# A change to a kernel

A Trainium2 kernel in Tile for eight cores. Each change is traced through the code before it is run; then its result is given, and at the end why.

## The inputs

From the reference program:

~~~python
kernel_name = 'mk_audio_tower_d1_tok_audfeat1024_r4_b59509'
~~~

The reference program's inputs, by name, type and shape, before any split over the cores:

~~~text
x: bfloat16 [64, 1, 750]
L0_tok_w1: bfloat16 [32, 1, 15]
L0_tok_b1: bfloat16 [32]
L0_tok_w2: bfloat16 [64, 32, 7]
L0_tok_b2: bfloat16 [64]
L0_tok_w3: bfloat16 [256, 64, 9]
L0_tok_b3: bfloat16 [256]
L0_tok_w4: bfloat16 [256, 8, 3]
L0_tok_b4: bfloat16 [256]
L0_tok_w5: bfloat16 [256, 256, 1]
L0_tok_b5: bfloat16 [256]
L0_tok_rope_freqs: bfloat16 [8]
L0_tok_norm_w: bfloat16 [256]
L0_attn_w_qkv: bfloat16 [256, 3072]
L0_attn_w_out: bfloat16 [1024, 256]
L0_attn_b_out: bfloat16 [256]
L0_attn_ln_gamma: bfloat16 [256]
L0_attn_ln_beta: bfloat16 [256]
L0_ffn_Wg: bfloat16 [256, 8]
L0_ffn_W1: bfloat16 [8, 256, 512]
L0_ffn_W2: bfloat16 [8, 512, 256]
~~~

## The kernel

This version passes the check below.

~~~python
import numpy as np
import ml_dtypes
import concourse.bass as bass
import concourse.tile as tile
from concourse import mybir
BF = mybir.dt.bfloat16
F32 = mybir.dt.float32
ACT = mybir.ActivationFunctionType
ALU = mybir.AluOpType
AX = mybir.AxisListType
CORES = ("core_a", "core_b", "hbm")
def input_shard_spec():
    return {"x": (CORES, None, None)}
def _consts():
    p = np.arange(128)
    gmask = (p[:, None] % 32) // 8 == np.arange(32)[None, :] // 8
    onehot = (p[:, None] % 16) // 2 == np.arange(8)[None, :]
    iota = np.tile(np.arange(8), (128, 1))
    sgn = np.tile(np.where(p % 2 == 0, 1, -1)[:, None], (1, 2))
    return np.concatenate([gmask, onehot, iota, sgn], 1).astype(ml_dtypes.bfloat16)
def kernel(tc, ins, outs):
    ET = mybir.EngineType
    with tc.manual_schedule(engines={ET.SP, ET.Activation, ET.DVE, ET.PE, ET.Pool}):
        _body(tc, ins, outs)
def _body(tc, ins, outs):
    nc = tc.nc
    V, S, G, T = nc.vector, nc.scalar, nc.gpsimd, nc.tensor
    out = outs[0]
    c1_d = nc.inline_tensor(_consts(), name="c1_d")
    def dap(name, offset, ap):
        return bass.AP(tensor=ins[name][:].tensor, offset=offset, ap=ap)
    def bc(ap, axis, n):
        a = [list(v) for v in ap.ap]
        a.insert(axis, [0, n])
        return bass.AP(tensor=ap.tensor, offset=ap.offset, ap=a)
    def bcol(ap):
        return bass.AP(tensor=ap.tensor, offset=ap.offset, ap=[list(ap.ap[0]), [0, 128]])
    with tc.sbuf_pool(name="sb", bufs=1) as sb:
        pools = []
        def push(name):
            pools.append(tc.psum_pool(name=name, bufs=1))
            pools.append(pools[-1].__enter__())
        def pop():
            pools.pop()
            pools.pop().__exit__(None, None, None)
        def t_(shape, dt, name):
            return sb.tile(shape, dt, name=name)
        def pt(name, dt=F32, bufs=4):
            return pools[-1].tile([128, 512 if dt == F32 else 1024], dt, name=name, tag="p", bufs=bufs)
        def pa(name, dt=F32, pool=1):
            return pools[pool].tile([128, 4, 512 if dt == F32 else 1024], dt, name=name, tag="A", bufs=1)
        def p8(name, dt=F32):
            return pt(name, dt, 8)
        fl = lambda x: x[:].rearrange("p a b -> p (a b)")
        f2 = lambda x: x.rearrange("p m n -> p (m n)")
        def warm(tile_, n):
            for o in range(0, n, tile_.shape[-1]):
                w = min(n - o, tile_.shape[-1])
                T.matmul(tile_[:, 0:w].rearrange("p (a n) -> p a n", n=128), lhsT=I, rhs=bc(I, 1, w // 128), start=True, stop=True, skip_group_check=True)
        frow = t_([128, 8], BF, "frow")
        xs = t_([8, 840], BF, "xs")
        w1p = t_([32, 64], BF, "w1p")
        w2n = t_([64, 32, 7], BF, "w2n")
        w3n = t_([128, 2, 64, 9], BF, "w3n")
        w3r = t_([128, 9, 64], BF, "w3r")
        w3a = [t_([128, 2, 128], BF, f"w3a{m}") for m in range(2)]
        w3b = [t_([128, 3, 128], BF, f"w3b{m}") for m in range(2)]
        z64 = t_([128, 64], BF, "z64")
        w4T = t_([128, 6, 128], BF, "w4T")
        w4n = t_([128, 2, 8, 3], BF, "w4n")
        w5n = t_([128, 2, 256], BF, "w5n")
        c1 = t_([128, 50], BF, "c1")
        sel = t_([128, 40], BF, "sel")
        pswap_t = t_([128, 128], BF, "pswap_t")
        masks = t_([128, 208], BF, "masks")
        vr = t_([128, 128], BF, "vr")
        vr2 = t_([128, 128], BF, "vr2")
        vr3 = t_([128, 128], BF, "vr3")
        brow1 = t_([128, 128], BF, "brow1")
        brow2 = t_([128, 128], BF, "brow2")
        vb = t_([128, 128], BF, "vb")
        nwp = t_([128, 2], BF, "nwp")
        gb = t_([128, 3, 2], BF, "gb")
        wg = t_([128, 2, 8], BF, "wg")
        wout = t_([128, 8, 256], BF, "wout")
        wqk = t_([128, 2, 2048], BF, "wqk")
        wvv = t_([128, 2, 1024], BF, "wvv")
        w1s = t_([128, 8, 2, 512], BF, "w1s")
        w2s = t_([128, 7, 4, 256], BF, "w2s")
        w2l = [t_([128, 2, 256], BF, f"w2l{i}") for i in range(2)]
        pswap, maskA, maskB = pswap_t[:], masks[:, 0:128], masks[:, 128:208]
        gmask, onehot, iota8, sgn = c1[:, 0:32], c1[:, 32:40], c1[0:40, 40:48], c1[:, 48:49]
        It = t_([128, 128], BF, "It")
        I = It[:]
        bmt = t_([128, 200], BF, "bmt")
        bm = bmt[:]
        onesA = t_([128, 128], BF, "onesA")
        onesB = t_([128, 128], BF, "onesB")
        onesN = t_([128, 128], BF, "onesN")
        one1 = t_([128, 32], BF, "one1")
        h2s = t_([128, 30, 8], BF, "h2s")
        h3p = t_([128, 2, 2, 7, 4], BF, "h3p")
        n1T = t_([128, 2, 2, 32], BF, "n1T")
        E = t_([128, 2, 8, 32], BF, "E")
        w2c = t_([128, 256], BF, "w2c")
        eps = t_([128, 4], F32, "eps")
        tc_ = t_([128, 2, 5, 8], F32, "tc_")
        ld, gd, ad = nc.sync.dma_start, G.dma_start, S.dma_start
        def vec_ld(q, v, i, nm_):
            q(out=v[2 * i:2 * i + 2, :], in_=dap(nm_, 0, [[128, 2], [1, 128]]))
        def row(v, r, n):
            return v[:], bc(I[:, r:r + 1], 2, n)[:, 0, :]
        S.preload_act_table_set("trig_and_small")
        V.memset(It[:], 1.0)
        V.memset(w1p[:], 0.0)
        V.memset(xs[:, 0:32], 0.0)
        V.memset(xs[:, 780:840], 0.0)
        V.memset(brow1[:], 0.0)
        V.memset(brow1[32:33, 0:96], -1.0e4)
        V.memset(brow1[64:65, 32:128], -1.0e4)
        V.memset(brow2[:], 0.0)
        V.memset(vr[:], 0.0)
        V.memset(vr3[:], 0.0)
        V.memset(vb[:], 0.0)
        wq = ins["L0_attn_w_qkv"]
        ld(out=frow[:], in_=dap("L0_tok_rope_freqs", 0, [[0, 128], [1, 8]]))
        ld(out=xs[:, 31:781], in_=ins["x"][:, 0, :])
        gd(out=w1p[:, 24:39], in_=ins["L0_tok_w1"][:, 0, :])
        ld(out=w3n[:], in_=ins["L0_tok_w3"][:, :, :].rearrange("(m p) c t -> p m c t", p=128))
        ld(out=brow1[0:1, :].rearrange("o (r c) -> o r c", r=4), in_=dap("L0_tok_b1", 0, [[0, 1], [0, 4], [1, 32]]))
        gd(out=w2n[:], in_=ins["L0_tok_w2"][:, :, :])
        G.affine_select(out=It[:], in_=It[:], pattern=[[-1, 128]], compare_op=ALU.is_equal, fill=0.0, base=0, channel_multiplier=1)
        gd(out=brow2[0:1, :].rearrange("o (r c) -> o r c", r=2), in_=dap("L0_tok_b2", 0, [[0, 1], [0, 2], [1, 64]]))
        vec_ld(gd, vr, 0, "L0_tok_norm_w")
        vec_ld(gd, vr3, 0, "L0_tok_b3")
        vec_ld(gd, vb, 0, "L0_tok_b4")
        ld(out=wqk[:, 0, 0:1024], in_=wq[0:128, 0:1024])
        V.memset(vr2[:], 0.0)
        ld(out=c1[:], in_=c1_d[:, :])
        ld(out=w4n[:], in_=ins["L0_tok_w4"][:, :, :].rearrange("(m p) c t -> p m c t", p=128))
        ld(out=wqk[:, 0, 1024:2048], in_=wq[0:128, 1024:2048])
        vec_ld(ld, vb, 1, "L0_tok_b5")
        ld(out=w5n[:], in_=ins["L0_tok_w5"][:, :, 0].rearrange("(m p) c -> p m c", p=128))
        ld(out=wout[:], in_=ins["L0_attn_w_out"][:, :].rearrange("(c p) n -> p c n", p=128))
        ld(out=wqk[:, 1], in_=wq[128:256, 0:2048])
        for i, nm_ in enumerate(("L0_attn_ln_gamma", "L0_attn_ln_beta", "L0_attn_b_out")):
            vec_ld(ld, vr2, i, nm_)
        ld(out=wg[:], in_=ins["L0_ffn_Wg"][:, :].rearrange("(k p) e -> p k e", p=128))
        ld(out=wvv[:], in_=wq[:, 2048:3072].rearrange("(k p) n -> p k n", p=128))
        for i in range(4):
            ld(out=w1s[:, 2 * i:2 * i + 2], in_=ins["L0_ffn_W1"][2 * i:2 * i + 2, :, :].rearrange("e (k p) n -> p e k n", p=128))
        for i, n in ((0, 2), (2, 2), (4, 2), (6, 1)):
            ld(out=w2s[:, i:i + n], in_=ins["L0_ffn_W2"][i:i + n, :, :].rearrange("e (k p) n -> p e k n", p=128))
        for i in range(2):
            ld(out=w2l[i][:], in_=ins["L0_ffn_W2"][7, 256 * i:256 * i + 256, :].rearrange("(k p) n -> p k n", p=128))
        xT = t_([128, 200], BF, "xT")
        w1T = t_([128, 128], BF, "w1T")
        V.memset(bm, 0.0)
        V.memset(bmt[0:1, :], 1.0)
        V.memset(bmt[32:33, 0:8], 1.0)
        V.memset(bmt[64:65, 192:200], 1.0)
        V.memset(xT[:], 0.0)
        V.memset(w1T[:], 0.0)
        for k in range(2):
            for t in range(5):
                V.memset(tc_[:, k, t, :], float(t / (2 * np.pi * (k + 1))))
        V.memset(z64[:], 0.0)
        V.memset(h3p[:], 0.0)
        zt = t_([128, 80], F32, "zt")
        zr = t_([128, 80], F32, "zr")
        sn = t_([128, 10, 8], F32, "sn")
        V.tensor_tensor(out=zt[:].rearrange("p (a f) -> p a f", f=8), in0=tc_[:].rearrange("p k t f -> p (k t) f"), in1=bc(frow[:], 1, 10), op=ALU.mult)
        V.tensor_scalar(out=zr[:], in0=zt[:], scalar1=12582912.0, scalar2=-12582912.0, op0=ALU.add, op1=ALU.add)
        V.tensor_tensor(out=zr[:], in0=zt[:], in1=zr[:], op=ALU.subtract)
        V.memset(w2c[:], 0.0)
        V.memset(h2s[:], 0.0)
        V.memset(w4T[:], 0.0)
        S.activation(out=sn[:].rearrange("p a f -> p (a f)"), in_=zr[:], func=ACT.Sin, scale=6.283185)
        S.preload_act_table_set("gelu_and_others")
        push("ps0")
        w3p = w3n[:, 0].rearrange("p c t -> p t c")
        w2p = w2n[:].rearrange("m c t -> m t c")
        w3f = w3r[:].rearrange("p t c -> p (t c)")
        pX = p8("pX", BF)
        for g in range(25):
            T.transpose(pX[0:39, 8 * g:8 * g + 8], xs[:, 32 * g:32 * g + 39], I[0:8, 0:8])
        V.tensor_copy(out=xT[0:39, :], in_=pX[0:39, 0:200])
        pW = p8("pW", BF)
        for j in range(4):
            T.transpose(pW[0:39, 32 * j:32 * j + 32], w1p[:, 24 - 8 * j:63 - 8 * j], I[0:32, 0:32])
        V.tensor_copy(out=w1T[0:39, :], in_=pW[0:39, 0:128])
        V.memset(n1T[:], 0.0)
        V.memset(E[:].rearrange("p h a n -> p (h a n)"), 0.0)
        G.tensor_copy(out=w3r[:], in_=w3n[:, 1].rearrange("p c t -> p t c"))
        sw = lambda x: x.rearrange("p (n two) -> p n two", two=2)
        for k in range(2):
            G.tensor_copy(out=sw(pswap)[:, :, k], in_=sw(I)[:, :, 1 - k])
        G.memset(masks[:], 0.0)
        G.tensor_copy(out=masks[0:4, 0:128].rearrange("p (r b) -> p r b", b=4), in_=bc(I[0:4, 0:4], 1, 32))
        G.tensor_scalar(out=masks[0:4, 128:208], in0=masks[0:4, 0:80], scalar1=-1.0, scalar2=1.0e30, op0=ALU.add, op1=ALU.mult)
        p1 = p8("p1")
        pB0 = [p8("pB0a", BF), p8("pB0b", BF)]
        pW2_ = p8("pW2_", BF)
        p2 = p8("p2")
        def t0(a, k):
            T.transpose(pB0[a // 2][64 * k:64 * k + 64, a % 2 * 128:a % 2 * 128 + 128], w3p[:, 2 * a + k, :], I)
        T.matmul(p1[:, 0:200], lhsT=brow1[:], rhs=bm, start=True, stop=False)
        T.matmul(p1[:, 0:200], lhsT=w1T[:], rhs=xT[:], start=False, stop=True)
        for k in range(7):
            o = 64 if k < 4 else 0
            T.transpose(pW2_[32 * (k % 4):32 * (k % 4) + 32, o:o + 64], w2p[:, k, :], I[0:64, 0:64])
        T.transpose(pW2_[96:128, 0:64], z64[0:64, 0:32], I[0:64, 0:64])
        V.tensor_copy(out=w2c[:, 64:192], in_=pW2_[:, 0:128])
        h1 = t_([128, 25, 8], BF, "h1")
        S.activation(out=fl(h1), in_=p1[:, 0:200], func=ACT.Gelu)
        for a in range(2):
            for k in range(2):
                t0(a, k)
        S.copy(out=fl(w3a[0]), in_=pB0[0][:, 0:256])
        T.matmul(p2[:, 0:184], lhsT=brow2[:], rhs=bm[:, 0:184], start=True, stop=False)
        for i, o in enumerate((128, 64, 0)):
            T.matmul(p2[:, 0:184], lhsT=w2c[:, o:o + 128], rhs=h1[:, i:i + 23, :].rearrange("p u b -> p (u b)"), start=False, stop=i == 2)
        S.activation(out=h2s[:, 4:27, :].rearrange("p u b -> p (u b)"), in_=p2[:, 0:184], func=ACT.Gelu)
        pN = p8("pN")
        T.matmul(pN[:, 0:2], lhsT=vr[:], rhs=I[:, 0:2], start=True, stop=True)
        for a in range(2, 4):
            for k in range(2):
                t0(a, k)
        T.transpose(pB0[1][0:64, 256:384], w3p[:, 8, :], I)
        T.transpose(pB0[1][64:128, 256:384], z64[:], I)
        S.copy(out=fl(w3b[0]), in_=pB0[1][:, 0:384])
        cf = t_([128, 10, 8], F32, "cf")
        cs = t_([128, 10], F32, "cs")
        cq = t_([128, 5], F32, "cq")
        nwq = t_([128, 2], F32, "nwq")
        nwf = t_([128, 2], F32, "nwf")
        cA = t_([128, 2, 2, 5, 4], BF, "cA")
        sB = t_([128, 2, 2, 5, 4], BF, "sB")
        pB1 = [p8("pB1a", BF), p8("pB1b", BF)]
        for a in range(4):
            T.transpose(pB1[a // 2][:, a % 2 * 128:a % 2 * 128 + 128], w3f[:, 128 * a:128 * a + 128], I)
        T.transpose(pB1[1][0:64, 256:384], w3f[:, 512:576], I)
        T.transpose(pB1[1][64:128, 256:384], z64[:], I)
        w4b = t_([128, 2, 3, 32], BF, "w4b")
        w4c = t_([128, 6, 32], BF, "w4c")
        for m in range(2):
            V.tensor_tensor(
                out=w4b[:, m].rearrange("p t (g i) -> p t g i", i=8), in0=bc(w4n[:, m].rearrange("p c t -> p t c"), 2, 4),
                in1=bc(gmask.rearrange("p (g i) -> p g i", i=8), 1, 3), op=ALU.mult)
        V.tensor_tensor(out=cf[:], in0=sn[:], in1=bc(onehot, 1, 10), op=ALU.mult)
        V.transpose(w4c[:].rearrange("p a n -> p (a n)"), w4b[:].rearrange("p m t n -> p (m t n)"))
        V.tensor_reduce(out=cs[:], in_=cf[:], axis=AX.X, op=ALU.add)
        V.tensor_copy(out=nwf[:], in_=pN[:, 0:2])
        V.scalar_tensor_tensor(out=cq[:], in0=cs[:, 5:10], scalar=-2.0, in1=cs[:, 5:10], op0=ALU.mult, op1=ALU.mult)
        V.tensor_copy(out=nwp[:], in_=nwf[:])
        V.tensor_scalar(out=cq[:], in0=cq[:], scalar1=1.0, scalar2=None, op0=ALU.add)
        def w4_out(q):
            V.tensor_copy(out=w4T[32 * q:32 * q + 32, :, 32 * q:32 * q + 32], in_=w4c[32 * q:32 * q + 32, :, :])
        V.tensor_copy(out=fl(w3a[1]), in_=pB1[0][:, 0:256])
        V.tensor_copy(out=fl(w3b[1]), in_=pB1[1][:, 0:384])
        w4_out(0)
        w4_out(1)
        w4_out(2)
        w4_out(3)
        w5T = t_([128, 2, 256], BF, "w5T")
        pB3 = [p8(f"pB3{k}", BF) for k in range(2)]
        def t5(k, copy):
            for m in range(2):
                T.transpose(pB3[k][:, m * 128:m * 128 + 128], w5n[:, m, 128 * k:128 * k + 128], I)
            copy(out=w5T[:, k, :], in_=pB3[k][:, 0:256])
        p3 = p8("p3")
        p4 = p8("p4")
        pN2 = p8("pN2")
        h2v = h2s[:].rearrange("p q (h b) -> p q h b", h=2)
        for m in range(2):
            T.matmul(p3[:, 40 * m:40 * m + 40], *row(vr3, m, 40), start=m == 0, stop=False, skip_group_check=True)
        T.matmul(pN2[:, 0:2], lhsT=pswap, rhs=nwp[:], start=True, stop=True)
        for m in range(2):
            if m:
                warm(p4, 128)
            o = p3[:, 40 * m:40 * m + 40].rearrange("p (h v b) -> p h v b", h=2, v=5)
            for a in range(4):
                r = h2v[:, 2 * a:2 * a + 21:5, :, :].rearrange("p q h b -> p h q b")
                T.matmul(o, lhsT=(w3a, w3b)[a // 2][m][:, a % 2, :], rhs=r, start=False, stop=False, skip_group_check=True)
            r = h2v[:, 8:29:5, :, :].rearrange("p q h b -> p h q b")
            T.matmul(o, lhsT=w3b[m][:, 2, :], rhs=r, start=False, stop=True, skip_group_check=True)
        h3f = h3p[:].rearrange("p m h v b -> p m h (v b)")
        S.activation(out=h3f[:, :, :, 4:24], in_=p3[:, 0:80].rearrange("p (m h n) -> p m h n", m=2, h=2), func=ACT.Gelu)
        t5(0, S.copy)
        ex4 = lambda a: bc(bc(a, 2, 4), 1, 2)
        t5(1, V.tensor_copy)
        V.tensor_scalar(out=nwq[:], in0=pN2[:, 0:2], scalar1=sgn, scalar2=None, op0=ALU.mult)
        for m in range(2):
            V.tensor_scalar(out=cA[:, m], in0=ex4(cq[:]), scalar1=nwf[:, m:m + 1], scalar2=None, op0=ALU.mult)
        for m in range(2):
            V.tensor_scalar(out=sB[:, m], in0=ex4(cs[:, 0:5]), scalar1=nwq[:, m:m + 1], scalar2=None, op0=ALU.mult)
        cAf = cA[:].rearrange("p m h t b -> p (m h t b)")
        sBf = sB[:].rearrange("p m h t b -> p (m h t b)")
        G.memset(onesA[:], 1.0 / 256)
        G.memset(onesB[:], 1.0e-5 / 256)
        G.memset(onesN[:], -1.0 / 256)
        for i, v in enumerate((1.0e-13, 1.0e-8, 1.0e-6, 1.0e-5)):
            G.memset(eps[:, i:i + 1], v)
        G.memset(one1[:], 1.0)
        G.memset(sel[:], 0.0)
        for g in range(4):
            h = g % 2
            G.tensor_copy(out=sel[32 * g:32 * g + 20, 20 * h:20 * h + 20], in_=I[32 * g:32 * g + 20, 32 * g:32 * g + 20])
        wt = [wout[:]]
        for n in (128, 64, 32, 16):
            nx = t_([128, 8, n], F32, f"wt{n}")
            G.tensor_tensor(out=nx[:], in0=wt[-1][:, :, 0:n], in1=wt[-1][:, :, n:2 * n], op=ALU.add)
            wt.append(nx[:])
        for m in range(2):
            T.matmul(p4[:, 40 * m:40 * m + 40], *row(vb, m, 40), start=m == 0, stop=False, skip_group_check=True)
        for m in range(2):
            o = p4[:, 40 * m:40 * m + 40]
            for k in range(3):
                T.matmul(o.rearrange("p (h n) -> p h n", h=2), lhsT=w4T[:, 3 * m + k, :], rhs=h3f[:, m, :, 4 * k:4 * k + 20], start=False, stop=k == 2, skip_group_check=True)
        h4 = t_([128, 2, 40], BF, "h4")
        S.activation(out=fl(h4), in_=p4[:, 0:80], func=ACT.Gelu)
        p5 = p8("p5")
        warm(p5, 384)
        for m in range(2):
            T.matmul(p5[:, 40 * m:40 * m + 40], *row(vb, 2 + m, 40), start=m == 0, stop=False, skip_group_check=True)
        for m in range(2):
            o = p5[:, 40 * m:40 * m + 40]
            for k in range(2):
                T.matmul(o, lhsT=w5T[:, k, 128 * m:128 * m + 128], rhs=h4[:, k, :], start=False, stop=k == 1, skip_group_check=True)
        h5 = t_([128, 2, 40], BF, "h5")
        S.activation(out=f2(h5[:]), in_=p5[:, 0:80], func=ACT.Gelu)
        S.preload_act_table_set("natural_log_exp_and_others")
        pop()
        push("psA")
        push("ps1")
        hA = t_([128, 2, 40], BF, "hA")
        hB = t_([128, 2, 40], BF, "hB")
        sq5 = t_([128, 2, 40], BF, "sq5")
        sqc = t_([128, 2, 40], BF, "sqc")
        cenb = t_([128, 2, 40], BF, "cenb")
        ms = t_([128, 8], F32, "ms")
        wbn = t_([128, 8], BF, "wbn")
        V.tensor_tensor(out=f2(hA[:]), in0=f2(h5[:]), in1=cAf, op=ALU.mult)
        V.tensor_tensor(out=f2(hB[:]), in0=f2(h5[:]), in1=sBf, op=ALU.mult)
        V.tensor_tensor(out=f2(sq5[:]), in0=f2(h5[:]), in1=f2(h5[:]), op=ALU.mult)
        pq = [pt("pq0"), pt("pq1")]
        pH = pt("pH")
        pS2 = pt("pS2")
        pS = pa("pS")[:, 0, :]
        warm(pH, 512)
        cenp = pH[:, 0:80].rearrange("p (m n) -> p m n", m=2)
        hup = pS2[:, 120:200].rearrange("p (m n) -> p m n", m=2)
        for i, (st, hx) in enumerate(((I, hA), (pswap, hB))):
            T.matmul(cenp, lhsT=st, rhs=hx[:], start=i == 0, stop=False)
            for k in range(2):
                T.matmul(cenp, lhsT=onesN[:], rhs=bc(hx[:, k, :], 1, 2), start=False, stop=i == 1 and k == 1)
        V.tensor_copy(out=f2(cenb[:]), in_=pH[:, 0:80])
        V.tensor_tensor(out=f2(sqc[:]), in0=f2(cenb[:]), in1=f2(cenb[:]), op=ALU.mult)
        for m in range(2):
            T.matmul(pS[:, 0:40], lhsT=onesB[:], rhs=sq5[:, m, :], start=m == 0, stop=False)
        def proj(b, cs_):
            for c in cs_:
                for w in range(2):
                    col = 1024 * w + 128 * (4 * b + c)
                    for k in range(2):
                        T.matmul(pq[b][:, (2 * c + w) * 40:(2 * c + w) * 40 + 40], lhsT=wqk[:, k, col:col + 128], rhs=cenb[:, k, :], start=k == 0, stop=k == 1)
        proj(0, range(2))
        for m in range(2):
            T.matmul(pS[:, 0:40], lhsT=onesA[:], rhs=sqc[:, m, :], start=False, stop=m == 1)
        proj(0, range(2, 4))
        proj(1, range(4))
        for m in range(2):
            T.matmul(pS2[:, 40:80], lhsT=onesA[:], rhs=sq5[:, m, :], start=m == 0, stop=m == 1)
        T.matmul(pS2[:, 104:110], lhsT=vr2[:], rhs=I[:, 0:6], start=True, stop=True)
        T.matmul(hup, lhsT=I, rhs=hA[:], start=True, stop=False)
        T.matmul(hup, lhsT=pswap, rhs=hB[:], start=False, stop=True)
        g1 = t_([128, 40], F32, "g1")
        r1 = t_([128, 40], F32, "r1")
        S.activation(out=g1[:], in_=pS[:, 0:40], func=ACT.Ln, bias=eps[:, 0:1])
        qk = t_([128, 8, 2, 40], BF, "qk")
        pqv = [p[:, 0:320].rearrange("p (c w n) -> p c w n", w=2, n=40) for p in pq]
        S.copy(out=qk[:, 0:4, 0, :], in_=pqv[0][:, :, 0, :])
        S.activation(out=g1[:], in_=g1[:], func=ACT.Exp, scale=-0.5)
        S.copy(out=qk[:, 4:8, 0, :], in_=pqv[1][:, :, 0, :])
        S.activation(out=r1[:], in_=pS2[:, 40:80], func=ACT.Ln, bias=eps[:, 1:2])
        S.activation(out=r1[:], in_=r1[:], func=ACT.Exp, scale=-0.5)
        dg = t_([128, 2, 128], BF, "dg")
        gng = t_([128, 2], BF, "gng")
        for b in range(2):
            V.tensor_tensor(out=qk[:, 4 * b:4 * b + 4, 1, :], in0=pqv[b][:, :, 1, :], in1=bc(g1[:], 1, 4), op=ALU.mult)
        V.tensor_tensor(out=n1T[:, :, :, 0:20], in0=cenb[:].rearrange("p m (h n) -> p m h n", h=2), in1=bc(g1[:].rearrange("p (h n) -> p h n", h=2), 1, 2), op=ALU.mult)
        V.tensor_copy(out=gb[:].rearrange("p a b -> p (a b)"), in_=pS2[:, 104:110])
        g1c = t_([128, 1], F32, "g1c")
        gj = t_([128, 40], F32, "gj")
        V.scalar_tensor_tensor(out=gj[:], in0=g1[:], scalar=float(32 ** -0.5), in1=sel[:], op0=ALU.mult, op1=ALU.mult, accum_out=g1c[:])
        btc = t_([128, 2], F32, "btc")
        hr = t_([128, 2, 40], F32, "hr")
        hcr = t_([128, 2, 40], F32, "hcr")
        hrb = t_([128, 2, 40], F32, "hrb")
        hrc = t_([128, 2, 40], F32, "hrc")
        pS4 = pa("pS4")
        for j in range(4):
            T.matmul(pS4[:, j, 0:80], lhsT=maskA, rhs=maskB, start=True, stop=False, skip_group_check=True)
        for c in range(8):
            c2i, x = c // 2, c % 2
            for half in range(2):
                g = 2 * x + half
                for j in range(4):
                    T.matmul(
                        pS4[32 * g:32 * g + 20, j, 20 * c2i:20 * c2i + 20],
                        lhsT=qk[32 * j:32 * j + 32, c, 0, 20 * half:20 * half + 20],
                        rhs=qk[32 * j:32 * j + 32, c, 1, 20 * half:20 * half + 20],
                        start=False, stop=True, skip_group_check=True, tile_position=(32 * j, 32 * g),
                    )
        wv = wvv[:].rearrange("p k (c x n) -> p k c x n", c=4, x=2)
        pV = pt("pV")
        for x in range(2):
            for k in range(2):
                T.matmul(pV[64 * x:64 * x + 64, :], lhsT=n1T[:, k].rearrange("p h n -> p (h n)"), rhs=wv[:, k, :, x, :], start=k == 0, stop=k == 1)
        for m in range(2):
            T.matmul(pS2[:, 112:113], lhsT=onesA[:], rhs=gb[:, 1, m:m + 1], start=False, stop=m == 1, skip_group_check=True)
        pD = pt("pD")
        warm(pD, 2048)
        S4v = pS4[:, :, 0:80].rearrange("p j (c n) -> p j c n", c=4)
        mx = t_([128, 2, 4, 2], F32, "mx")
        sc = t_([128, 2, 8, 20], F32, "sc")
        PT = t_([128, 2, 8, 32], BF, "PT")
        vs = [t_([128, 256], BF, f"vs{hf}") for hf in range(2)]
        sh = lambda hf: S4v[:, :, 2 * hf:2 * hf + 2, :]
        for hf in range(2):
            V.tensor_reduce(out=mx[:, hf], in_=sh(hf), axis=AX.X, op=ALU.max)
        for hf in range(2):
            V.tensor_tensor(out=sc[:, hf].rearrange("p (j c) n -> p j c n", j=4), in0=sh(hf), in1=bc(mx[:, hf], 3, 20), op=ALU.subtract)
            S.activation(out=E[:, hf, :, 0:20], in_=sc[:, hf], func=ACT.Exp, scale=g1c[:, 0:1])
        for hf in range(2):
            S.copy(out=vs[hf][:], in_=pV[:, 256 * hf:256 * hf + 256])
        V.tensor_tensor(out=hcr[:], in0=cenp, in1=bc(r1[:], 1, 2), op=ALU.mult)
        V.tensor_tensor(out=hr[:], in0=hup, in1=bc(r1[:], 1, 2), op=ALU.mult)
        V.tensor_tensor(out=btc[:], in0=gb[:, 1, :], in1=bc(pS2[:, 112:113], 1, 2)[:, :, 0], op=ALU.subtract)
        for hf in range(2):
            V.transpose(PT[:, hf].rearrange("p a n -> p (a n)"), E[:, hf].rearrange("p a n -> p (a n)"))
        V.tensor_reduce(out=ms[:], in_=wt[-1], axis=AX.X, op=ALU.add)
        V.tensor_scalar(out=wbn[:], in0=ms[:], scalar1=-1.0 / 256, scalar2=None, op0=ALU.mult)
        G.tensor_tensor(out=hrc[:], in0=hcr[:], in1=bc(btc[:], 2, 40), op=ALU.add)
        G.tensor_tensor(out=hrb[:], in0=hr[:], in1=bc(gb[:, 1, :], 2, 40), op=ALU.add)
        pop()
        push("psB")
        pO = [pa("pO0"), pa("pO1", pool=3)]
        rec = [t_([128, 4, 40], F32, f"rec{hf}") for hf in range(2)]
        oT = [t_([128, 4, 40], BF, f"oT{hf}") for hf in range(2)]
        for hf in range(2):
            for j in range(4):
                for g in range(4):
                    T.matmul(
                        pO[hf][32 * j:32 * j + 32, g, 0:40].rearrange("p (c n) -> p c n", c=2),
                        lhsT=one1[32 * g:32 * g + 20, :], rhs=PT[32 * g:32 * g + 20, hf, 2 * j:2 * j + 2, 0:20],
                        start=True, stop=True, skip_group_check=True, tile_position=(32 * g, 32 * j),
                    )
            for j in range(4):
                for g in range(4):
                    for c in range(2):
                        T.matmul(
                            pO[hf][32 * j:32 * j + 32, g, 40 + 20 * c:60 + 20 * c],
                            lhsT=vs[hf][32 * g:32 * g + 20, 128 * c + 32 * j:128 * c + 32 * j + 32], rhs=PT[32 * g:32 * g + 20, hf, 2 * j + c, 0:20],
                            start=True, stop=True, skip_group_check=True, tile_position=(32 * g, 32 * j),
                        )
        for hf in range(2):
            S.activation(out=rec[hf][:], in_=pO[hf][:, :, 0:40], func=ACT.Ln)
            S.activation(out=rec[hf][:], in_=rec[hf][:], func=ACT.Exp, scale=-1.0)
            V.tensor_tensor(out=oT[hf][:], in0=pO[hf][:, :, 40:80], in1=rec[hf][:], op=ALU.mult)
        for m in range(2):
            V.tensor_scalar(out=dg[:, m, :], in0=I, scalar1=gb[:, 0, m:m + 1], scalar2=None, op0=ALU.mult)
        V.tensor_scalar(out=gng[:], in0=gb[:, 0, :], scalar1=-1.0 / 256, scalar2=None, op0=ALU.mult)
        pW2 = pa("pW2")[:, 0, :]
        oTv = [o[:].rearrange("p (x h) (c n) -> p x h c n", x=2, c=2) for o in oT]
        aov = pW2[:, 0:80].rearrange("p (m n) -> p m n", m=2)
        for m in range(2):
            T.matmul(pW2[:, 40 * m:40 * m + 40], *row(vr2, 4 + m, 40), start=m == 0, stop=False, skip_group_check=True)
        for m in range(2):
            T.matmul(aov, lhsT=bcol(gb[:, 2, m:m + 1]), rhs=bc(onesN[:, 0:40], 1, 2), start=False, stop=False, skip_group_check=True)
        for c in range(8):
            r = oTv[c // 4][:, c % 2, :, (c // 2) % 2, :]
            T.matmul(pW2[:, 0:80].rearrange("p (m h n) -> p m h n", m=2, h=2), lhsT=bcol(wbn[:, c:c + 1]), rhs=bc(r, 1, 2), start=False, stop=False, skip_group_check=True)
            for m in range(2):
                o = pW2[:, 40 * m:40 * m + 40]
                T.matmul(o.rearrange("p (h n) -> p h n", h=2), lhsT=wout[:, c, 128 * m:128 * m + 128], rhs=r, start=False, stop=c == 7, skip_group_check=True)
        warm(pO[1][:, 3, 128:512], 512)
        sqa = t_([128, 2, 40], BF, "sqa")
        aob = t_([128, 2, 40], BF, "aob")
        S.activation(out=f2(sqa[:]), in_=pW2[:, 0:80], func=ACT.Square)
        V.tensor_copy(out=f2(aob[:]), in_=pW2[:, 0:80])
        pop()
        push("ps2")
        pT_ = pt("pT_")
        pT2 = pt("pT2")
        for m in range(2):
            T.matmul(pT_[:, 0:40], lhsT=onesA[:], rhs=sqa[:, m, :], start=m == 0, stop=m == 1)
        t1c = pT2[:, 0:80].rearrange("p (m n) -> p m n", m=2)
        for m in range(2):
            T.matmul(t1c, lhsT=bcol(gng[:, m:m + 1]), rhs=bc(aob[:, m, :], 1, 2), start=m == 0, stop=False, skip_group_check=True)
        for m in range(2):
            T.matmul(t1c[:, m, :], lhsT=dg[:, m, :], rhs=aob[:, m, :], start=False, stop=True, skip_group_check=True)
        g2 = t_([128, 40], F32, "g2")
        S.activation(out=g2[:], in_=pT_[:, 0:40], func=ACT.Ln, bias=eps[:, 2:3])
        S.activation(out=g2[:], in_=g2[:], func=ACT.Exp, scale=-0.5)
        t1 = t_([128, 2, 40], F32, "t1")
        V.tensor_tensor(out=t1[:], in0=aov, in1=bc(gb[:, 0, :], 2, 40), op=ALU.mult)
        h2c = t_([128, 2, 40], F32, "h2c")
        n2 = t_([128, 2, 40], BF, "n2")
        V.tensor_tensor(out=h2c[:], in0=t1c, in1=bc(g2[:], 1, 2), op=ALU.mult)
        V.tensor_tensor(out=f2(n2[:]), in0=f2(h2c[:]), in1=f2(hrc[:]), op=ALU.add)
        sq2 = t_([128, 2, 40], BF, "sq2")
        V.tensor_tensor(out=f2(sq2[:]), in0=f2(n2[:]), in1=f2(n2[:]), op=ALU.mult)
        h2r = t_([128, 2, 40], F32, "h2r")
        h2b = t_([128, 2, 40], BF, "h2b")
        G.tensor_tensor(out=h2r[:], in0=t1[:], in1=bc(g2[:], 1, 2), op=ALU.mult)
        for m in range(2):
            perm = lambda x: x.rearrange("p (h t b) -> p h t b", h=2, t=5)
            G.tensor_tensor(out=h2b[:, m, :].rearrange("p (h b t) -> p h t b", h=2, b=4), in0=perm(h2r[:, m, :]), in1=perm(hrb[:, m, :]), op=ALU.add)
        warm(pT_, 1024)
        pR = pt("pR")
        for k in range(2):
            T.matmul(pR[0:40, 0:8], lhsT=n2[:, k, :], rhs=wg[:, k, :], start=k == 0, stop=k == 1)
        cbs = t_([128, 8, 40], BF, "cbs")
        hE = [t_([128, 2, 4, 40], BF, f"hE{b}") for b in range(4)]
        hQ = [t_([128, 2, 4, 40], BF, f"hQ{b}") for b in range(4)]
        hbt = lambda x: x.rearrange("p (h t b) -> p h b t", h=2, t=5)
        flat = lambda x: x[:].rearrange("p e c n -> p (e c n)")
        pEA = pa("pEA")
        pU = pt("pU")
        pE = [pEA[:, 1, :], pt("pE1"), pt("pE2"), pEA[:, 2, :]]
        pC = pt("pC")
        pRes = pt("pRes")
        def w1_mm(b):
            for ei in range(2):
                for hc in range(4):
                    o = pE[b][:, 160 * ei + 40 * hc:160 * ei + 40 * hc + 40].rearrange("p (h b t) -> p h b t", h=2, b=4)
                    for k in range(2):
                        T.matmul(o, lhsT=w1s[:, 2 * b + ei, k, 128 * hc:128 * hc + 128], rhs=hbt(n2[:, k, :]), start=k == 0, stop=k == 1)
        def relu(b):
            S.activation(out=flat(hE[b]), in_=pE[b][:, 0:320], func=ACT.Relu)
        def sq(b):
            V.tensor_tensor(out=flat(hQ[b]), in0=flat(hE[b]), in1=flat(hE[b]), op=ALU.mult)
        def comb(e, n=2):
            q4 = hQ[e // 2][:, e % 2:e % 2 + n]
            V.tensor_tensor(out=q4, in0=q4, in1=bc(cbs[:, e:e + n, :], 2, 4), op=ALU.mult)
        lg = t_([40, 8], F32, "lg")
        lgm = t_([40, 8], F32, "lgm")
        m8 = t_([40, 8], F32, "m8")
        i8 = t_([40, 8], mybir.dt.uint32, "i8")
        em2 = t_([40, 2, 8], F32, "em2")
        em = t_([40, 8], F32, "em")
        ex = t_([40, 8], F32, "ex")
        zs = t_([40, 4], F32, "zs")
        g3 = t_([40, 3], F32, "g3")
        cb = t_([128, 8], BF, "cb")
        h2T = t_([40, 256], F32, "h2T")
        V.memset(cb[:], 0.0)
        for m in range(2):
            T.matmul(pU[0:40, 0:1], lhsT=sq2[:, m, :], rhs=onesA[:, 0:1], start=m == 0, stop=m == 1)
        for b in range(3):
            w1_mm(b)
        S.activation(out=g3[:, 0:1], in_=pU[0:40, 0:1], func=ACT.Ln, bias=eps[0:40, 3:4])
        S.activation(out=g3[:, 1:2], in_=g3[:, 0:1], func=ACT.Exp, scale=-0.5)
        V.tensor_copy(out=lg[:], in_=pR[0:40, 0:8])
        V.max(out=m8[:], in_=lg[:])
        V.max_index(out=i8[:], in_max=m8[:], in_values=lg[:])
        V.tensor_scalar(out=lgm[:], in0=lg[:], scalar1=m8[:, 0:1], scalar2=None, op0=ALU.subtract)
        V.tensor_tensor(out=em2[:], in0=bc(i8[:, 0:2], 2, 8), in1=bc(iota8, 1, 2), op=ALU.is_equal)
        V.tensor_tensor(out=em[:], in0=em2[:, 0, :], in1=em2[:, 1, :], op=ALU.max)
        S.activation(out=ex[:], in_=lgm[:], func=ACT.Exp, scale=g3[:, 1:2], accum_out=zs[:, 0:1])
        V.scalar_tensor_tensor(out=cb[0:40, :], in0=em[:], scalar=1.0, in1=ex[:], op0=ALU.mult, op1=ALU.mult, accum_out=zs[:, 1:2])
        relu(0)
        for e in range(8):
            T.matmul(pC[:, 40 * e:40 * e + 40].rearrange("p (h b t) -> p h b t", h=2, b=4), lhsT=bcol(cb[:, e:e + 1]), rhs=hbt(I[:, 0:40]), start=True, stop=True)
        w1_mm(3)
        for m in range(2):
            T.matmul(pRes[0:40, 128 * m:128 * m + 128], lhsT=h2b[:, m, :], rhs=I, start=True, stop=True)
        relu(1)
        S.copy(out=cbs[:].rearrange("p e n -> p (e n)"), in_=pC[:, 0:320])
        relu(2)
        relu(3)
        S.activation(out=flat(hQ[3]), in_=flat(hE[3]), func=ACT.Square)
        S.activation(out=g3[:, 2:3], in_=g3[:, 0:1], func=ACT.Exp, scale=-1.0)
        S.copy(out=h2T[:], in_=pRes[0:40, 0:256])
        sq(0)
        G.tensor_tensor(out=flat(hQ[1]), in0=flat(hE[1]), in1=flat(hE[1]), op=ALU.mult)
        comb(0)
        sq(2)
        comb(2)
        comb(4)
        comb(6)
        V.scalar_tensor_tensor(out=zs[:, 2:3], in0=zs[:, 0:1], scalar=1.0e-8, in1=zs[:, 1:2], op0=ALU.mult, op1=ALU.add)
        V.reciprocal(out=zs[:, 3:4], in_=zs[:, 2:3])
        V.tensor_tensor(out=zs[:, 3:4], in0=zs[:, 3:4], in1=g3[:, 2:3], op=ALU.mult)
        pAcc = pt("pAcc")
        acc = pAcc[:, 0:80].rearrange("p (m n) -> p m n", m=2)
        for e in range(7):
            for m in range(2):
                for hc in range(4):
                    T.matmul(acc[:, m, :], lhsT=w2s[:, e, hc, 128 * m:128 * m + 128], rhs=hQ[e // 2][:, e % 2, hc, :], start=e == 0 and m == 0 and hc == 0, stop=e == 6 and hc == 3, skip_group_check=True)
        yb = t_([128, 2, 40], BF, "yb")
        S.copy(out=f2(yb[:]), in_=pAcc[:, 0:80])
        pF = [pt("pF0"), pt("pF1")]
        mine = t_([40, 256], BF, "mine")
        def wide(m, w, hcs, start, stop):
            for hc in hcs:
                T.matmul(pF[m][0:40, 0:128], lhsT=hQ[3][:, w[0], hc, :], rhs=w[1](hc)[:, 128 * m:128 * m + 128], start=start and hc == hcs[0], stop=stop and hc == hcs[-1])
        e7 = (1, lambda hc: w2l[hc // 2][:, hc % 2, :])
        for h in range(2):
            for m in range(2):
                wide(m, e7, range(2 * h, 2 * h + 2), h == 0, False)
        for m in range(2):
            T.matmul(pF[m][0:40, 0:128], lhsT=yb[:, m, :], rhs=I, start=False, stop=True)
        for m in range(2):
            V.scalar_tensor_tensor(out=mine[:, 128 * m:128 * m + 128], in0=pF[m][0:40, 0:128], scalar=zs[:, 3:4], in1=h2T[:, 128 * m:128 * m + 128], op0=ALU.mult, op1=ALU.add)
        every = t_([40, 8, 256], BF, "every")
        with tc.collective(replica_groups=[list(range(8))], shared_outs=[every[:]], sems=1) as cc:
            (recv,) = cc.sems
            cc.remote_dma_broadcast_einops(every[:], mine[:], remote_sem=recv, repeat="R p f -> S p R f")
            cc.wait_inc(recv, 16, acquire=[every[:]])
        ov = out[:, :, :].rearrange("(r b) t f -> (b t) r f", r=8)
        nc.sync.dma_start(out=ov, in_=every[:])
        pop()
        pop()
~~~

## The check

Each version is built for the chip and then run in the instruction-level simulator with its race detector on. The run must end, and the outputs must be finite and agree with the reference within bounds. A version can fail by a data race, a semaphore race, a deadlock, NaN or inf, wrong values, a read of memory that it has not written, or a refusal by the build. The simulator fills memory that was never written with NaN and refuses most reads of bytes that still belong to an earlier tile. Tile gives a tile its slot at its first write; tiles of one tag take their slots in the order in which the code first writes them, while other ready work may be reordered; a deadlock over slots is found when the kernel is built. The race detector takes semaphore waits and drains, with what follows from them, as order. Queue order serves between TensorE's matmuls and transposes, except in the row-tile case below; on another engine it does not order a compute instruction's write after an earlier compute instruction's read, whatever the distance. It also counts as data races, when nothing orders them, two engines on one PSUM bank and 32-partition quadrant, reads included; two matmuls from different row tiles of one tiling mode into one bank and quadrant; and two Pool instructions in which different Q7 cores both read or both write the same 16 partitions, the cores being counted from each operand's start partition. A wait on an engine's compute instruction covers its earlier compute instructions. Most reads of SBUF or PSUM bytes last written under another tensor's name are refused, padding included.

## Change 1, to the kernel above

~~~diff
--- before.py
+++ after.py
@@ -530,7 +530,7 @@
         pU = pt("pU")
         pE = [pEA[:, 1, :], pt("pE1"), pt("pE2"), pEA[:, 2, :]]
         pC = pt("pC")
-        pRes = pt("pRes")
+        pRb = pt("pRb")
         def w1_mm(b):
             for ei in range(2):
                 for hc in range(4):
@@ -554,7 +554,9 @@
         zs = t_([40, 4], F32, "zs")
         g3 = t_([40, 3], F32, "g3")
         cb = t_([128, 8], BF, "cb")
-        h2T = t_([40, 256], F32, "h2T")
+        rw = t_([128, 1], BF, "rw")
+        rb = t_([128, 40], BF, "rb")
+        V.memset(rw[:], 0.0)
         V.memset(cb[:], 0.0)
         for m in range(2):
             T.matmul(pU[0:40, 0:1], lhsT=sq2[:, m, :], rhs=onesA[:, 0:1], start=m == 0, stop=m == 1)
@@ -574,25 +576,25 @@
         for e in range(8):
             T.matmul(pC[:, 40 * e:40 * e + 40].rearrange("p (h b t) -> p h b t", h=2, b=4), lhsT=bcol(cb[:, e:e + 1]), rhs=hbt(I[:, 0:40]), start=True, stop=True)
         w1_mm(3)
-        for m in range(2):
-            T.matmul(pRes[0:40, 128 * m:128 * m + 128], lhsT=h2b[:, m, :], rhs=I, start=True, stop=True)
+        S.activation(out=g3[:, 2:3], in_=g3[:, 0:1], func=ACT.Exp, scale=-1.0)
         relu(1)
         S.copy(out=cbs[:].rearrange("p e n -> p (e n)"), in_=pC[:, 0:320])
         relu(2)
         relu(3)
+        V.scalar_tensor_tensor(out=zs[:, 2:3], in0=zs[:, 0:1], scalar=1.0e-8, in1=zs[:, 1:2], op0=ALU.mult, op1=ALU.add)
+        V.reciprocal(out=zs[:, 3:4], in_=zs[:, 2:3])
+        sq(0)
+        V.tensor_tensor(out=rw[0:40, :], in0=zs[:, 3:4], in1=g3[:, 2:3], op=ALU.mult)
+        T.matmul(pRb[:, 0:40].rearrange("p (h b t) -> p h b t", h=2, b=4), lhsT=bcol(rw[:]), rhs=hbt(I[:, 0:40]), start=True, stop=True)
+        S.copy(out=rb[:], in_=pRb[:, 0:40])
         S.activation(out=flat(hQ[3]), in_=flat(hE[3]), func=ACT.Square)
-        S.activation(out=g3[:, 2:3], in_=g3[:, 0:1], func=ACT.Exp, scale=-1.0)
-        S.copy(out=h2T[:], in_=pRes[0:40, 0:256])
-        sq(0)
         G.tensor_tensor(out=flat(hQ[1]), in0=flat(hE[1]), in1=flat(hE[1]), op=ALU.mult)
         comb(0)
         sq(2)
         comb(2)
         comb(4)
         comb(6)
-        V.scalar_tensor_tensor(out=zs[:, 2:3], in0=zs[:, 0:1], scalar=1.0e-8, in1=zs[:, 1:2], op0=ALU.mult, op1=ALU.add)
-        V.reciprocal(out=zs[:, 3:4], in_=zs[:, 2:3])
-        V.tensor_tensor(out=zs[:, 3:4], in0=zs[:, 3:4], in1=g3[:, 2:3], op=ALU.mult)
+        V.tensor_tensor(out=hQ[3][:, 1], in0=hQ[3][:, 1], in1=bc(rb[:], 1, 4), op=ALU.mult)
         pAcc = pt("pAcc")
         acc = pAcc[:, 0:80].rearrange("p (m n) -> p m n", m=2)
         for e in range(7):
@@ -600,20 +602,22 @@
                 for hc in range(4):
                     T.matmul(acc[:, m, :], lhsT=w2s[:, e, hc, 128 * m:128 * m + 128], rhs=hQ[e // 2][:, e % 2, hc, :], start=e == 0 and m == 0 and hc == 0, stop=e == 6 and hc == 3, skip_group_check=True)
         yb = t_([128, 2, 40], BF, "yb")
-        S.copy(out=f2(yb[:]), in_=pAcc[:, 0:80])
+        V.tensor_tensor(out=yb[:], in0=acc, in1=bc(rb[:], 1, 2), op=ALU.mult)
         pF = [pt("pF0"), pt("pF1")]
         mine = t_([40, 256], BF, "mine")
         def wide(m, w, hcs, start, stop):
             for hc in hcs:
                 T.matmul(pF[m][0:40, 0:128], lhsT=hQ[3][:, w[0], hc, :], rhs=w[1](hc)[:, 128 * m:128 * m + 128], start=start and hc == hcs[0], stop=stop and hc == hcs[-1])
         e7 = (1, lambda hc: w2l[hc // 2][:, hc % 2, :])
-        for h in range(2):
-            for m in range(2):
-                wide(m, e7, range(2 * h, 2 * h + 2), h == 0, False)
-        for m in range(2):
-            T.matmul(pF[m][0:40, 0:128], lhsT=yb[:, m, :], rhs=I, start=False, stop=True)
-        for m in range(2):
-            V.scalar_tensor_tensor(out=mine[:, 128 * m:128 * m + 128], in0=pF[m][0:40, 0:128], scalar=zs[:, 3:4], in1=h2T[:, 128 * m:128 * m + 128], op0=ALU.mult, op1=ALU.add)
+        for m in range(2):
+            T.matmul(pF[m][0:40, 0:128], lhsT=h2b[:, m, :], rhs=I, start=True, stop=False)
+            wide(m, e7, range(2), False, False)
+        for m in range(2):
+            T.matmul(pF[m][0:40, 0:128], lhsT=yb[:, m, :], rhs=I, start=False, stop=False)
+        for m in range(2):
+            wide(m, e7, range(2, 4), False, True)
+        S.copy(out=mine[:, 0:128], in_=pF[0][0:40, 0:128])
+        V.tensor_copy(out=mine[:, 128:256], in_=pF[1][0:40, 0:128])
         every = t_([40, 8, 256], BF, "every")
         with tc.collective(replica_groups=[list(range(8))], shared_outs=[every[:]], sems=1) as cc:
             (recv,) = cc.sems
~~~

### Trace

1. The diff, hunk by hunk.
 - `pRes` becomes `pRb`: the same pool `ps2`, tag "p" (4 banks).
 - `h2T` (fp32 [40,256]) goes. `rw` (BF [128,1]) and `rb` (BF [128,40]) come, with `V.memset(rw[:], 0.0)`.
 - The two `pRes` transposes go. The `g3[:, 2:3]` Exp moves ahead of `relu(1)`. The `zs` chain and `sq(0)` move ahead of the combs. `rw`, a matmul into `pRb` and `S.copy(out=rb…)` are new. `hQ[3][:, 1]` is scaled by `rb`.
 - `yb` is now a DVE multiply of `acc` by `rb`.
 - `pF[m]` opens with `h2b` against `I`, then takes e7 hc 0-1, `yb`, and e7 hc 2-3. `mine` is written half by ScalarE and half by VectorE.

2. Slots of tag "p". First writes on PE run `pT_`, `pT2`, `pR`, `pU`, `pE1`, `pE2`, `pC`, `pRb`, `pAcc`, `pF0`, `pF1`. With four slots, `pE1` and `pE2` follow `pT_` and `pT2`, `pC` follows `pR`, `pRb` follows `pU`, `pAcc` follows `pE1`, `pF0` follows `pC`, and `pF1` follows `pE2`. The last reader of `pU` is the Ln into `g3[:, 0:1]`, which needs only the `pU` matmuls. `pE1` frees at `relu(1)`, `pE2` at `relu(2)`, and `pC` at the `cbs` copy. All three precede `S.copy(out=rb…)` on ScalarE, so none of these releases depends on `pRb`.

3. Does the new loop PE → ACT → PE close a cycle? PE reaches the `pRb` matmul after `w1_mm(3)` and waits for `rw`. VectorE reaches `rw` through `zs[:, 2:3]`, the reciprocal and `sq(0)`. These need `zs[:, 0:1]` from the `ex` activation, `zs[:, 1:2]` from the `cb` instruction, `hE[0]` from `relu(0)`, and `g3[:, 2:3]`. All of the ScalarE sources stand ahead of the `rb` copy, and the Exp for `g3[:, 2:3]` needs only `g3[:, 0:1]`. `relu(1)` to `relu(3)` wait for `w1_mm`, and the `cbs` copy waits for the `pC` matmuls; all of those precede `pRb` on PE. `comb(0)` needs `cbs` and comes after `rw` on VectorE. Every edge points backward in the listing, so there is no cycle.

4. Are all 128 rows of `rw` written before the matmul reads them? `lhsT=bcol(rw[:])` reads [128 rows, step 0 × 128]. The memset covers 128 rows, and the DVE write replaces rows 0 to 39 with [40,1] operands `zs[:, 3:4]` and `g3[:, 2:3]`. Rows 40-127 are 0, and they meet zeros of `I[:, 0:40]`. The output therefore fills columns 0-39 of all 128 partitions, which is exactly what `S.copy(out=rb[:], in_=pRb[:, 0:40])` reads. No stale byte is read.

5. Token order. `n2` columns are in (h t b) order, from the `p3` view "(h v b)". `lg`, `zs` and `g3` have `n2` columns as partitions, so they are (h t b) too. `w1_mm` reads `hbt(n2)` and writes "(h b t)", so `hE`, `hQ`, `acc` and `pF` rows are (h b t). In `pRb`, output element (h,b,t) equals `rw[h*20 + t*4 + b]`, stored at h*20 + b*5 + t. Middle trip: h=0, b=1, t=2 reads token 9 and stores at 7. That agrees with `hQ` and with `cbs`, which use the same view.

6. That exposes a disagreement in the earlier code: `scalar=zs[:, 3:4]` applied partition p in (h t b) order to `pF` row p in (h b t) order. Row 7 received the factor of token 7 (t=1, b=3) rather than of token 9. Does the reordering belong? The output view "(r b) t f -> (b t) r f" needs rows (b t), which `h2b` also has through its "(h b t)" output. The new `rb` gives every token its own factor, so the change is toward the exact formula. The old version passing means only that its mismatch stayed inside the bounds.

7. Is each expert scaled exactly once? `acc` takes e = 0..6; e=6 reads `hQ[3][:, 0]`, which has only `cbs`. `yb = acc * rb` then scales all seven. e=7 reads `hQ[3][:, 1]`, scaled by `comb(6)` and then by `rb`. `h2b` enters unscaled. The sum is residual + rb·Σ, with rb = 1/(var+eps) × 1/zs2, the same factor as before. The extra bf16 roundings, on `rw` and on the e7 slice, are each relative errors of about 0.4 percent or less on the FFN term. The residual was already bf16 in `h2b`, and multiplying by `I` adds no rounding.

8. Accumulation groups in `pF`. For m=0: `h2b` with start=True, then hc 0,1 with start=False; for m=1 the same in another tile. The Trainium skill says a first matmul clears the has_written bits over its whole bank and written quadrants. `pF0` and `pF1` are different tiles of one bank each, so neither clears the other. Next comes `yb` with start=False, then hc 2, 3, with stop only at hc=3 since `hcs[-1]` is 3. In the first `wide` call, `range(2)` has start=False and stop=False. Each group has one start and one stop, and every matmul has output [0:40, 0:128].

9. Operand legality. `yb` has in0 `acc` in PSUM and in1 `rb` in SBUF, one PSUM tensor as the Trainium skill permits for VectorE. The shapes are [128,2,40] with `bc(rb[:],1,2)`. The `hQ[3][:, 1]` multiply is [128,4,40] against `bc(rb[:],1,4)`, in place and exact in overlap. It is a two-source operation, so the two-port split hazard does not apply. The `pRb` output has 2×4×5 = 40 columns, within a bank. All operands start at partition 0, so no VectorE pair starts in differing quadrants.

10. Neighbours on the engines. On ScalarE the Square into `hQ[3]` follows the `rb` copy, and `comb(6)` must wait on it across engines; Tile tracks that from the access. On VectorE, reciprocal → `rw` and `comb(6)` → the `rb` scaling are same-engine read-after-writes that Tile also tracks. The matmuls reading `hQ[3][:, 1]` come after that scaling in the listing. The moved Exp feeds VectorE, and its wait is now at `rw` instead of the later multiply.

11. PSUM sharing. ScalarE reads `pF0` while PE may write `pF1` and VectorE later reads `pF1`; those are separate banks. VectorE reads `pAcc` while PE fills `pF0` and `pF1`, again separate banks. The `rb` copy reads `pRb` while PE starts `pAcc`, another slot. None of these banks is reached by two engines without a data dependency.

12. `mine` now has two writers, columns 0-127 by ScalarE and 128-255 by VectorE. The broadcast reads `mine[:]`, so it depends on both writes. Those two are disjoint, and the whole [40,256] is covered. The receive count stays `cc.wait_inc(recv, 16…)` with one broadcast. How the collective emits its waits is not printed, but the source is the same tracked tile.

13. Removed names. `pRes` and `h2T` have no remaining use, and `zs[:, 3:4]` is now read only by `rw`. SBUF shrinks, since `h2T` took 1024 bytes per partition and `rb` takes 80.

14. Weighing. No fault stands. The riskiest new access is the PE read of `rw` through a step-0 view, together with the ScalarE wait on `pRb`. It closes because `V.memset(rw[:], 0.0)` covers rows 40-127 and the `g3[:, 2:3]` Exp was moved ahead of the `rb` copy. The small remainder of doubt lies in the two-writer source of the collective and in rounding. The forecast is a pass.

Verdict before the run: it passes the check (chance of passing: 90 in 100).

### Result

The version passed the check.

## Why change 1 passed

A near version read memory that it had not written, or went out of bounds:

~~~text
concourse.bass_interp.WorkerFailure: Worker process crashed during simulation: 1 (exit code 1), 2 (exit code 1), 3 (exit code 1), 4 (exit code 1), 5 (exit code 1), 6 (exit code 1), 7 (exit code 1), 8 (exit code 1)
Worker 1 raised RuntimeError: Attempt to read data for psum tensor pRb_806 (id: 36) accessed memory that's potentially conflicting with
- pO1_614 (line 51, id: 26)
- pU_802 (line 49, id: 32)
~~~

From that version to this one:

~~~diff
--- before.py
+++ after.py
@@ -582,6 +582,4 @@
         relu(2)
         relu(3)
-        S.copy(out=rb[:], in_=pRb[:, 0:40])
-        S.activation(out=flat(hQ[3]), in_=flat(hE[3]), func=ACT.Square)
         V.scalar_tensor_tensor(out=zs[:, 2:3], in0=zs[:, 0:1], scalar=1.0e-8, in1=zs[:, 1:2], op0=ALU.mult, op1=ALU.add)
         V.reciprocal(out=zs[:, 3:4], in_=zs[:, 2:3])
@@ -589,4 +587,6 @@
         V.tensor_tensor(out=rw[0:40, :], in0=zs[:, 3:4], in1=g3[:, 2:3], op=ALU.mult)
         T.matmul(pRb[:, 0:40].rearrange("p (h b t) -> p h b t", h=2, b=4), lhsT=bcol(rw[:]), rhs=hbt(I[:, 0:40]), start=True, stop=True)
+        S.copy(out=rb[:], in_=pRb[:, 0:40])
+        S.activation(out=flat(hQ[3]), in_=flat(hE[3]), func=ACT.Square)
         G.tensor_tensor(out=flat(hQ[1]), in0=flat(hE[1]), in1=flat(hE[1]), op=ALU.mult)
         comb(0)
~~~

The change most easily breaks where `rb` is filled. `S.copy(out=rb[:], in_=pRb[:, 0:40])` must be written after the matmul that first writes `pRb`, because a tile gets its slot and its contents only at that first write. Here the copy stands directly after `T.matmul(pRb[:, 0:40]...)`, and that matmul stands after the DVE write of `rw[0:40, :]`, so each read has its producer earlier in the listing.

The near version has the same copy just after `relu(3)`, ahead of the `zs` chain and the matmul. It therefore reads `pRb` before any write under that name. The message says the read of `pRb_806` conflicts with `pO1_614` and `pU_802`, earlier tiles. `pU` is the tile whose slot `pRb` follows when the first writes of tag "p" are counted by four. The rule, from the stated check and the message, is that most reads of bytes last written under another tensor's name are refused.

The rest holds too. `V.memset(rw[:], 0.0)` covers the rows of `rw` that the [40,1] write leaves out. The `g3[:, 2:3]` Exp was moved ahead of `relu(1)`, so ScalarE does not need to pass the `rb` copy to produce an input of `rw`.

On a chip. No chip run of this version is shown, and a pass in the simulator leaves that open.

The trace in hindsight. The forecast was right. Steps 3 and 4 carry it: `rw` and then `pRb` are written before the `rb` copy, and no ScalarE instruction behind that copy feeds `rw`. The near version's failure shows that order to be the deciding one. Step 2's slot count, with `pRb` after `pU`, agrees with the message naming `pU_802`.

Step 13 is false in "`zs[:, 3:4]` is now read only by `rw`" only if other readers exist; none are printed, so it stands. Step 1 is loose in one place: `sq(0)` already stood ahead of `comb(0)`, and what changed on VectorE is that `zs[:, 2:3]` and the reciprocal now precede it. Step 12 left the collective's waits open; the run settles that for the simulator. Step 6's account of the earlier token mismatch follows from the printed views, but its effect on the error is not run.

To carry over. When a value is newly routed through a PSUM tile, check that the copy out of it is written after the matmul that fills it, and that nothing queued behind that copy on its engine feeds the matmul.
